# A change to a kernel

A Trainium2 kernel in raw Bass. Each change is traced through the code before it is run; then its result is given, and at the end why.

## The inputs

From the reference program:

~~~python
kernel_name = 'mk_adaln_attn_ffn_d2_seqx_r4_0ed9b6'
~~~

The reference program's inputs, by name, type and shape:

~~~text
x: float32 [4, 512, 512]
fside_BxSxS_0: float32 [4, 512, 512]
cond_512: float32 [4, 128]
L0_cond_w: float32 [512]
L0_cond_u: float32 [512]
L0_attn_Wq: float32 [512, 2048]
L0_attn_Wk: float32 [512, 2048]
L0_attn_Wv: float32 [512, 2048]
L0_attn_Wg: float32 [512, 48]
L0_attn_Wo: float32 [2048, 512]
L0_cond2_w: float32 [512]
L0_cond2_u: float32 [512]
L0_ffn_router_w: float32 [8, 512]
L0_ffn_gate_w: float32 [8, 352, 512]
L0_ffn_up_w: float32 [8, 352, 512]
L0_ffn_down_w: float32 [8, 512, 352]
L1_cond_w: float32 [512]
L1_cond_u: float32 [512]
L1_attn_w_attn: float32 [512, 1536]
L1_attn_b_attn: float32 [1536]
L1_attn_w_proj: float32 [512, 512]
L1_attn_b_proj: float32 [512]
L1_cond2_w: float32 [512]
L1_cond2_u: float32 [512]
L1_ffn_W0: float32 [2048, 512]
L1_ffn_bias0: float32 [2048]
L1_ffn_W1: float32 [512, 2048]
L1_ffn_bias1: float32 [512]
~~~

## The kernel

This version passes the check below. Parts that the changes do not touch are left out, as marked.

~~~python
from contextlib import ExitStack
import numpy as np
import concourse.bass as bass
from concourse import mybir
ALU = mybir.AluOpType
ACT = mybir.ActivationFunctionType
AX = mybir.AxisListType.X
F32 = mybir.dt.float32
F16 = mybir.dt.float16
BF16 = mybir.dt.bfloat16
I32 = mybir.dt.int32
P = 128
B, T, C = 4, 512, 512
CC = C // P
TT = T // P
# ... lines 16 to 26 left out
E, I = 8, 352
KI = (I + P - 1) // P
NT = B * TT
# ... lines 30 to 32 left out
WSCALE = 64.0
class Tally:
    def __init__(self, sem, start=0):
        self.sem, self.n, self.base = sem, start, 0
# ... lines 37 to 47 left out
        self.nc, self.ctx, self.d = nc, ctx, dram
    def sem(self, name):
        return self.nc.alloc_semaphore(name=name)
# ... lines 51 to 53 left out
    nc, ctx = k.nc, k.ctx
    k.ident = ctx.enter_context(nc.sbuf_tensor("ident", [P, P], F32))
    k.ident_b = ctx.enter_context(nc.sbuf_tensor("ident_b", [P, P], BF16))
    k.causal_b = ctx.enter_context(nc.sbuf_tensor("causal_b", [P, P], BF16))
    k.slot = ctx.enter_context(nc.sbuf_tensor("slot", [P, NT], I32))
    k.weight = ctx.enter_context(nc.sbuf_tensor("weight", [P, NT], F32))
# ... lines 60 to 74 left out
    def __init__(self, k, ctx, name, tiles, slots, raws=1, apart=None):
        nc = k.nc
        self.k, self.tiles, self.raws, self.apart = k, tiles, raws, apart
        def sb(n, s):
            return ctx.enter_context(nc.sbuf_tensor(f"{name}_{n}", s, F32))
# ... lines 80 to 87 left out
        self.stored = [k.sem(f"{name}_stored{i}") for i in range(slots)]
        self.loaded = [k.sem(f"{name}_loaded{i}") for i in range(tiles)]
# ... lines 90 to 95 left out
    def act_load(self, act, tile, b, c, units_done):
        src = self.source(b, c)
        if units_done is not None:
            act.wait_ge(self.s["eukv"], units_done)
        act.dma_start(self.kt[tile][:], src).then_inc(self.loaded[tile], 16)
# ... lines 101 to 194 left out
def wkv_setup(k):
    nc, d, ctx = k.nc, k.d, k.ctx
# ... lines 197 to 199 left out
    with ExitStack() as tmp:
        def sb(n, s):
            return tmp.enter_context(nc.sbuf_tensor("ws_" + n, s, F32))
# ... lines 203 to 206 left out
        less, inv = sb("less", [P, B, UNITS]), sb("inv", [P, B, UNITS])
        loaded, act_step, step = k.sem("ws_loaded"), k.sem("ws_act_step"), Tally(k.sem("ws_dve_step"))
        with nc.Block() as block:
            @block.sync
            def _(sp):
                sp.dma_start(wu[:], d["wu"]).then_inc(loaded, 16)
                sp.dma_start(cond[:].rearrange("p b n -> p (b n)"),
                             d["cond"].partition_broadcast(P)).then_inc(loaded, 16)
            @block.scalar
            def _(act):
                act.wait_ge(loaded, 32)
                act.activation(ew[:], wu[:, 0, :], ACT.Exp).then_inc(act_step, 1)
                act.activation(eu[:], wu[:, 1, :], ACT.Exp).then_inc(act_step, 1)
                act.wait_ge(act_step, 2)
                act.activation(dk[:], ew[:], ACT.Exp, scale=-1.0).then_inc(act_step, 1)
                act.wait_ge(step.sem, 1)
                act.activation(tf[:], csum[:], ACT.Sigmoid).then_inc(act_step, 1)
                act.preload_act_table_set("natural_log_exp_and_others")
# ... lines 225 to 248 left out
def layer0_attn(k):
    nc, d = k.nc, k.d
    G = H0 // CC
    with ExitStack() as ctx:
        def sb(n, s, dt=F32):
            return ctx.enter_context(nc.sbuf_tensor("a0_" + n, s, dt))
        zeros = sb("zeros", [P, C])
        wraw = sb("wraw", [P, 3, CC, D0])
        w16 = sb("w16", [P, 2, 2, 3, CC, D0], F16)
# ... lines 258 to 263 left out
        yf = sb("yf", [P, T])
        y16 = sb("y16", [P, 2, CC, T], F16)
# ... lines 266 to 292 left out
        ps = [ctx.enter_context(nc.psum_tensor(f"ps0_s{i}", [P, 512], F32)) for i in range(3)]
        psq = [ctx.enter_context(nc.psum_tensor(f"ps0_q{i}", [P, 512], F32)) for i in range(2)]
        psv = ctx.enter_context(nc.psum_tensor("ps0_v", [P, 512], F32))
        pso = ctx.enter_context(nc.psum_tensor("ps0_o", [P, 512], F32))
# ... lines 297 to 331 left out
        kept = nc.dram_tensor("wqkv0_split", [H0 + 1] + list(w16.shape[:1]) + list(w16.shape[2:]), F16)
# ... lines 333 to 353 left out
        with nc.Block() as block:
# ... lines 355 to 359 left out
                def keep(h, i):
                    dst = kept[bass.ds(h, 1)].rearrange("a p m k c n -> p (a m) k c n")
                    sp.dma_start(dst, w16[:, i]).then_inc(s[f"w_kept{i}"], 16)
# ... lines 363 to 451 left out
                def y_low(c, n):
                    pool.wait_ge(s["yhi"], n + 1)
                    pool.tensor_tensor(ynew(1, c, n), yf[:], ynew(0, c, n), ALU.subtract).then_inc(s["ylo"], 1)
# ... lines 455 to 477 left out
                        pool.sem_inc(s["y_here"], 16)
# ... lines 479 to 520 left out
                def y_log(n):
                    act.wait_ge(s["x_loaded"], n * 16 + 16)
                    if not (isinstance(n, int) and n == 0):
                        act.wait_ge(s["yf"], n)
                    act.activation(sg[:], xc[:], ACT.Exp, scale=-1.0).then_inc(s["sig_step"], 1)
                    act.wait_ge(s["sig_step"], n + 1)
                    act.activation(sg[:], sg[:], ACT.Ln, bias=1.0).then_inc(s["sig"], 1)
                def y_invert(n):
                    act.wait_ge(s["lsum"], n + 1)
                    act.activation(sg[:], sg[:], ACT.Exp, scale=-1.0).then_inc(s["inv"], 1)
                def y_high(c, n):
                    act.wait_ge(s["yf"], n + 1)
                    act.activation(ynew(0, c, n), yf[:], ACT.Copy).then_inc(s["yhi"], 1)
# ... lines 534 to 728 left out
            def _(dve):
                dve.sem_inc(s["acc"], 1)
                def log_sum(n, u):
                    dve.wait_ge(s["sig"], n + 1)
                    dve.wait_ge(wkv.s["ln"], u + 1)
                    guarded_log(dve, sg[:], wkv.nl[0][:, 1, :], sg[:]).then_inc(s["lsum"], 1)
                def condition(n, b, c):
                    dve.wait_ge(s["inv"], n + 1)
                    if not (isinstance(n, int) and n == 0):
                        dve.wait_ge(s["ylo"], n)
                    conditioned(dve, yf[:], wkv.nl[0][:, 0, :], wkv.constant("fomd", b, c * LAYERS),
                                sg[:]).then_inc(s["yf"], 1)
# ... lines 741 to 814 left out
                def group(b, c, first, output_before):
                    u, u1 = group_units(b, c)
                    bn, it = (b + 1) % B, b * CC + c
                    for i in range(G):
# ... lines 819 to 846 left out
                        if i == 1 and not final(b):
                            log_sum((b + 1) * CC + c, u)
# ... lines 849 to 867 stand in the diff
    with ExitStack() as ctx:
        def sb(n, s, dt=F32):
            return ctx.enter_context(nc.sbuf_tensor("mr_" + n, s, dt))
        wr = sb("wr", [P, CC, E])
        xt = sb("xt", [P, 2, CC, T])
# ... lines 873 to 876 left out
        first = sb("first", [P, E])
# ... lines 878 to 903 left out
        x_loaded = [k.sem(f"mr_x_loaded{i}") for i in range(2)]
        nl_loaded = [k.sem(f"mr_nl_loaded{c}") for c in range(CC)]
        with nc.Block() as block:
            @block.sync
            def _(sp):
                sp.dma_start(wr[:], d["router"]).then_inc(s["router"], 16)
                for b in range(B):
                    if b >= 2:
                        sp.wait_ge(s["rows_ps"], (b - 1) * TT)
                    sp.dma_start(xt[:, b % 2], d["x1"][b].rearrange("c p n -> p c n")).then_inc(x_loaded[b % 2], 16)
                    for c in range(CC):
# ... lines 915 to 923 stand in the diff
# ... lines 924 to 991 left out
            def _(dve):
# ... lines 993 to 1042 left out
                dve.tensor_copy(k.slot[:], slotf[:]).then_inc(s["slots"], 1)
                then(dve.tensor_tensor(past, tile_no[:], ends[:].unsqueeze(1).to_broadcast([P, SLOT_TILES, E]),
                                       ALU.is_ge))
# ... lines 1046 to 1052 stand in the diff
            return ctx.enter_context(nc.sbuf_tensor("me_" + n, s, dt))
        xin = sb("xin", [P, 2, C])
        xT = sb("xT", [P, 2, C])
        sg = sb("sg", [P, I])
        gs = sb("gs", [P, I])
# ... lines 1058 to 1063 stand in the diff
        psa = ctx.enter_context(nc.psum_tensor("pse_a", [P, 512], F32))
        psd = ctx.enter_context(nc.psum_tensor("pse_d", [P, 512], F32))
        s = {n: k.sem("me_" + n) for n in (
# ... lines 1067 to 1070 left out
        UNITS = B * CC
# ... lines 1072 to 1077 left out
        with nc.Block() as block:
            @block.sync
            def _(sp):
                def load(j):
                    if j >= 2:
                        sp.wait_ge(s["x_ps"], j - 1)
                    sp.dma_start(xin[:, j % 2, :], d["slot_x"][j * P:(j + 1) * P, :]).then_inc(s[f"x{j % 2}"], 16)
                def store(j):
                    sp.wait_ge(s["y"], j + 1)
# ... lines 1087 to 1092 stand in the diff
                    store(j)
                for i in range(2):
# ... lines 1095 to 1109 stand in the diff
                def turn_x(j):
# ... lines 1111 to 1153 left out
            def _(act):
# ... lines 1155 to 1157 left out
                def sigmoid(j):
# ... lines 1159 to 1165 left out
                    act.activation(sg[:], sg[:], ACT.Exp, scale=-1.0).then_inc(s["sig"], 1)
                def sums(i):
                    u, step = divmod(i, 4)
                    if step == 0 and u + 1 < UNITS:
# ... lines 1170 to 1180 stand in the diff
                take_x(1)
# ... lines 1182 to 1189 left out
            def _(dve):
# ... lines 1191 to 1221 left out
                for j in range(1, SLOT_TILES):
# ... lines 1223 to 1228 left out
                        mul(j)
# ... lines 1230 to 1340 stand in the diff
        bp = sb("bp", [P, CC])
# ... lines 1342 to 1345 left out
        yf = sb("yf", [P, T])
        y16 = sb("y16", [P, 2, CC, T], F16)
# ... lines 1348 to 1362 left out
        ot16 = sb("ot16", [P, 2, CC, T], F16)
        x3 = sb("x3", [P, CC, T])
# ... lines 1365 to 1372 stand in the diff
        PARTS = ((0, 0), (0, 1), (1, 0))
        wkv = Wkv(k, ctx, "wkv3", 1, 1)
        LAYER = 3
        AHEAD = CC + 1
        UNITS = 2 * CC
# ... lines 1378 to 1385 left out
        def cols(t, j, lo=0, hi=None):
            bank, c0 = score_columns(j)
            hi = P * (j + 1) if hi is None else hi
# ... lines 1389 to 1394 stand in the diff
            @block.sync
            def _(sp):
                def xg(b, c, n):
                    x = d["x2"][bass.ds(b, 1), c].rearrange("a p n -> (a p) n")
                    nl = d["numlog"][2, bass.ds(b, 1), c].rearrange("a p m n -> (a p) m n")
                    if not (isinstance(n, int) and n == CC):
# ... lines 1401 to 1410 stand in the diff
                    sp.wait_ge(s["x3"], b * CC + CC)
                    sp.dma_start(dst, x3[:]).then_inc(s["x3_stored"], 16)
                def stack(n, q, kind):
                    sp.wait_ge(s["qk_low"], n * 2 + kind + 1)
# ... lines 1415 to 1419 left out
                def batch(b, first):
                    for q in range(CC):
                        for kind in range(2):
                            stack(b * CC + q + 1, q + 1, kind)
                        bn, cn = chunk_after(b, q, AHEAD + 1)
# ... lines 1425 to 1445 stand in the diff
                store(B - 1)
                sp.wait_ge(s["x3_stored"], 16 * B)
                sp.wait_ge(s["x_loaded"], 32 * (B * CC + AHEAD + 1 - CC))
                sp.wait_ge(s["stacked"], (B * CC + 1) * 16 * 6)
            @block.gpsimd
            def _(pool):
                def y_low(c, n):
                    pool.wait_ge(s["yhi"], n + 1)
                    y = y_of(n)
                    pool.tensor_tensor(y[:, 1, c, :], yf[:], y[:, 0, c, :], ALU.subtract).then_inc(s["ylo"], 1)
                def v_low(n, q):
                    pool.wait_ge(s["vhi"], n + 1)
                    pool.tensor_tensor(v16[:, q % 2, 1], vf[:], v16[:, q % 2, 0], ALU.subtract).then_inc(s["vlo"], 1)
                def qk_low(n, kind):
# ... lines 1460 to 1473 stand in the diff
                        if q % 2 == 0 and (q or not first):
# ... lines 1475 to 1483 stand in the diff
                            wkv.pool_eukv(pool, 0, unit(b, q)[0])
                batch(0, True)
                with pool.Fori(1, B) as b:
# ... lines 1487 to 1489 left out
            def _(act):
# ... lines 1491 to 1497 stand in the diff
                    act.activation(sg[:, side, :], x, ACT.Exp, scale=-1.0).then_inc(s["sig_step"], 1)
                    act.wait_ge(s["sig_step"], n + 1)
                    act.activation(sg[:, side, :], sg[:, side, :], ACT.Ln, bias=1.0).then_inc(s["sig"], 1)
                def y_invert(n, side):
                    act.wait_ge(s["lsum"], n + 1)
                    act.activation(sg[:, side, :], sg[:, side, :], ACT.Exp, scale=-1.0).then_inc(s["inv"], 1)
                def y_high(c, n):
                    act.wait_ge(s["yf"], n + 1)
                    act.activation(y_of(n)[:, 0, c, :], yf[:], ACT.Copy).then_inc(s["yhi"], 1)
# ... lines 1507 to 1531 left out
                def turned_high(h, i):
                    for bank, width in ((0, 512), (1, 512), (2, 256)):
                        act.wait_ge(s["turned"], h * 3 + bank + 1)
                        act.activation(t16[:, i % 2, 0, bank, 0:width], ps[i % 2][bank][:, 0:width],
                                       ACT.Copy).then_inc(s["thi"], 1)
                act.preload_act_table_set("natural_log_exp_and_others")
# ... lines 1538 to 1553 stand in the diff
                        for i in range(HPC):
                            h = b * H1 + (q * HPC + i)
                            if i == 1 and (q or not first):
# ... lines 1557 to 1568 stand in the diff
                                if q % 2:
                                    wkv.act_load(act, 0, *unit_after(b, q)[1], unit_after(b, q)[0])
# ... lines 1571 to 1581 stand in the diff
# ... lines 1582 to 1588 left out
                act.wait_ge(wkv.stored[0], 16 * UNITS)
# ... lines 1590 to 1607 stand in the diff
# ... lines 1608 to 1616 left out
                def turn(h, i):
                    pe.wait_ge(s["expd"], h * TT + TT)
                    for bank, tiles in ((0, (0,)), (1, (1, 3)), (2, (2,))):
                        for m in tiles:
                            _, c0 = turned_columns(m)
                            for j in range(m, TT):
                                mm = pe.transpose(ps[i % 2][bank][:, c0 + (j - m) * P:c0 + (j - m + 1) * P],
                                                  cols(ef[:, i % 2], j, m * P, (m + 1) * P), k.ident[:])
                        mm.then_inc(s["turned"], 1)
# ... lines 1626 to 1631 stand in the diff
# ... lines 1632 to 1642 left out
                def output(co):
                    for c in range(CC):
                        for n, (op, wpart) in enumerate(PARTS):
# ... lines 1646 to 1653 stand in the diff
                project_v(0, 0)
                scores(0, 0, 0)
                def batch(b, first):
                    for q in range(CC):
                        it = b * CC + q
                        qn = (q + 1) % CC
                        for i in range(HPC):
# ... lines 1661 to 1668 stand in the diff
# ... lines 1669 to 1694 left out
                            if i == 1:
# ... lines 1696 to 1699 left out
                                project_qk(it + 1, qn, 1)
# ... lines 1701 to 1706 stand in the diff
# ... lines 1707 to 1719 left out
            def _(dve):
                def numlog(n):
                    return nl0[:, n] if isinstance(n, int) and n < CC else nlc[:]
                def log_sum(n, side):
                    dve.wait_ge(s["sig"], n + 1)
                    if isinstance(n, int) and n < CC:
                        dve.wait_ge(s["first_nl"], 16)
                    guarded_log(dve, sg[:, side, :], numlog(n)[:, 1, :], sg[:, side, :]).then_inc(s["lsum"], 1)
                def condition(n, side, b, c):
                    dve.wait_ge(s["inv"], n + 1)
                    if not (isinstance(n, int) and n == 0):
                        dve.wait_ge(s["ylo"], n)
                    conditioned(dve, yf[:], numlog(n)[:, 0, :], wkv_at(b, c), sg[:, side, :]).then_inc(s["yf"], 1)
# ... lines 1733 to 1766 left out
                def output(b, co):
                    dve.wait_ge(s["proj"], b * CC + co + 1)
                    if co == 0:
# ... lines 1770 to 1789 stand in the diff
                        for i in range(HPC):
# ... lines 1791 to 1800 left out
                            if last_output:
# ... lines 1802 to 1810 stand in the diff
# ... lines 1811 to 1818 left out
                            if i >= 2 and q % 2:
# ... lines 1820 to 1825 stand in the diff
# ... lines 1826 to 1832 left out
def layer1_ffn(k):
    nc, d = k.nc, k.d
    with ExitStack() as ctx:
        def sb(n, s, dt=F32):
            return ctx.enter_context(nc.sbuf_tensor("f_" + n, s, dt))
        NQ = 4
        HN, CN = F // NQ, C // NQ
# ... lines 1840 to 1842 left out
        w1 = sb("w1", [P, 2, NQ, NF, CN], F16)
        b0 = sb("b0", [P, NF])
        b1 = sb("b1", [P, CC])
        xt = sb("xt", [P, 2, CC, T])
        nl = sb("nl", [P, CC, 2, T])
        yf = sb("yf", [P, CC, T])
# ... lines 1849 to 1859 left out
        UNITS = (B - FIRST) * CC
# ... lines 1861 to 1865 left out
        def split_piece(i, part):
            return w0[:, part, i] if i < NQ else w1[:, part, i - NQ]
# ... lines 1868 to 1908 left out
            def _(pool):
                for u in range(UNITS):
                    wkv.pool_prepare(pool, u, u)
                    if u % CC == 0:
                        pool.wait_ge(s["y"], (FIRST + u // CC) * CC)
                    wkv.join(pool, u, 0, 0)
# ... lines 1915 to 2062 left out
    inv = np.float32(1.0) / np.float32(10000.0) ** (np.arange(half, dtype=np.float32) / np.float32(half))
# ... lines 2064 to 2066 left out
    scale = np.float32(D0 ** -0.5)
# ... lines 2068 to 2077 left out
    down = np.zeros((E, KI * P, C), np.float32)
# ... lines 2079 to 2126 left out
~~~

## The check

Each version is built for the chip and then run in the instruction-level simulator with its race detector on. The run must end, and the outputs must be finite and agree with the reference within bounds. A version can fail by a data race, a semaphore race, a deadlock, NaN or inf, wrong values, a read of memory that it has not written, or a refusal by the build. The simulator fills memory that was never written with NaN and refuses most reads of bytes that still belong to an earlier tile.

## Change 1, to the kernel above

~~~diff
--- before.py
+++ after.py
@@ -849,19 +849,24 @@
                 rope(0, 0)
                 rope(0, 1)
                 run(dve, group, lambda: [output(B * CC - 1, co, B * CC) for co in range(CC)])
+EARLY = 6
+EARLY_PIECES = 6
 class ExpertWeights:
     def __init__(self, k, ctx):
         self.gate_up = ctx.enter_context(k.nc.sbuf_tensor("gate_up", [P, E, 2, CC, I], F32))
         self.down = ctx.enter_context(k.nc.sbuf_tensor("down", [P, E, KI, C], F32))
         self.loaded = [k.sem(f"expert_loaded{e}") for e in range(E)]
+        self.d = k.d
+    def load(self, sp, e):
+        sp.dma_start(self.gate_up[:, e], self.d["gate_up"][:, e]).then_inc(self.loaded[e], 16)
+        sp.dma_start(self.down[:, e], self.d["down"][:, e]).then_inc(self.loaded[e], 16)
 def moe_and_attention(k):
-    with ExitStack() as ctx:
-        w = ExpertWeights(k, ctx)
-        moe_route(k, w)
-        moe_experts(k, w)
-    with ExitStack() as ctx:
-        w = Layer1Weights(k, ctx)
-        moe_combine(k, w)
+    with ExitStack() as outer:
+        with ExitStack() as ctx:
+            experts = ExpertWeights(k, ctx)
+            moe_route(k, experts)
+            w = Layer1Weights(k, outer)
+            moe_experts(k, experts, w)
         layer1_attn(k, w)
 def moe_route(k, w):
     nc, d = k.nc, k.d
@@ -915,9 +920,8 @@
                         if b:
                             sp.wait_ge(s["y"], (b - 1) * CC + c + 1)
                         sp.dma_start(nl[:, c], d["numlog"][1, b, c]).then_inc(nl_loaded[c], 16)
-                for e in range(E):
-                    sp.dma_start(w.gate_up[:, e], d["gate_up"][:, e]).then_inc(w.loaded[e], 16)
-                    sp.dma_start(w.down[:, e], d["down"][:, e]).then_inc(w.loaded[e], 16)
+                for e in range(EARLY):
+                    w.load(sp, e)
             @block.gpsimd
             def _(pool):
                 pool.memset(ones[:], 1.0).then_inc(s["const"], 1)
@@ -1046,7 +1050,7 @@
                 then(dve.tensor_reduce(expertf[:], past, AX, ALU.add))
                 then(dve.tensor_scalar(expertf[:], expertf[:], float(E - 1), None, ALU.min))
                 then(dve.tensor_copy(k.tile_expert[:], expertf[:]))
-def moe_experts(k, w):
+def moe_experts(k, w, w1):
     nc, d = k.nc, k.d
     with ExitStack() as ctx:
         def sb(n, s, dt=F32):
@@ -1058,6 +1062,7 @@
         a = sb("a", [P, 2, KI * P])
         aT = sb("aT", [P, KI * P])
         yo = sb("yo", [P, 2, C])
+        raw = sb("raw", [P, CC, P])
         psx = ctx.enter_context(nc.psum_tensor("pse_x", [P, 512], F32))
         psg = ctx.enter_context(nc.psum_tensor("pse_g", [P, 512], F32))
         psu = ctx.enter_context(nc.psum_tensor("pse_u", [P, 512], F32))
@@ -1087,6 +1092,8 @@
                     sp.dma_start(d["slot_y"][j * P:(j + 1) * P, :], yo[:, j % 2, :]).then_inc(s[f"stored{j % 2}"], 16)
                 load(0)
                 load(1)
+                for e in range(EARLY, E):
+                    w.load(sp, e)
                 for j in range(SLOT_TILES):
                     if j + 2 <= SLOT_TILES:
                         load(j + 2)
@@ -1095,15 +1102,21 @@
                     sp.wait_ge(s[f"stored{i}"], 16 * ((SLOT_TILES + 1 - i) // 2))
             @block.gpsimd
             def _(pool):
-                for e in range(E):
+                def ready(e):
                     pool.wait_ge(w.loaded[e], 32)
                     pool.sem_inc(s["experts"], 1)
+                for e in range(EARLY):
+                    ready(e)
                 wkv.pool_ekv(pool, 0, 0)
+                for e in range(EARLY, E):
+                    ready(e)
                 for u in range(UNITS):
                     wkv.pool_eukv(pool, u % 2, u)
                     if u + 1 < UNITS:
                         wkv.pool_ekv(pool, (u + 1) % 2, u + 1)
                     wkv.join(pool, u, u % 2, u // 2)
+                    if u % 2 and u // 2 < EARLY_PIECES:
+                        w1.pool_low(pool, raw, u // 2)
             @block.tensor
             def _(pe):
                 pe.wait_ge(s["a_pad"], 1)
@@ -1170,11 +1183,16 @@
                         wkv.act_prepare(act, (u + 1) % 2, u + 1, (u + 1) // 2 + 1)
                     if step == 1 and u + 2 < UNITS:
                         wkv.act_load(act, u % 2, (u + 2) // CC, (u + 2) % CC, u + 1)
+                    if step == 1 and u % 2 == 0 and 0 < u // 2 < EARLY_PIECES:
+                        w1.act_load(act, raw, u // 2)
+                    if step == 1 and u % 2 and u // 2 < EARLY_PIECES:
+                        w1.act_split(act, raw, u // 2)
                     if step == 3:
                         wkv.act_log(act, u, u % 2, *unit(u), u // 2)
                         wkv.act_store(act, u, u % 2, LAYER, u // CC, u % CC)
                 for tile in range(2):
                     wkv.act_load(act, tile, 0, tile, None)
+                w1.act_load(act, raw, 0)
                 take_x(0)
                 wkv.act_prepare(act, 0, 0, 1)
                 sigmoid(0)
@@ -1230,111 +1248,44 @@
                     out(j - 1)
                 take_a(last)
                 out(last)
-def moe_combine(k, w):
-    nc, d = k.nc, k.d
-    with ExitStack() as ctx:
-        def sb(n, s, dt=F32):
-            return ctx.enter_context(nc.sbuf_tensor("mc_" + n, s, dt))
-        got = sb("got", [P, NT, C])
-        yw = sb("yw", [P, 2, C])
-        xt = sb("xt", [P, 2, CC, T])
-        ps = [ctx.enter_context(nc.psum_tensor(f"psc_{i}", [P, 512], F32)) for i in range(2)]
-        s = {n: k.sem("mc_" + n) for n in ("x0", "x1", "weighted", "turned", "x2", "stored")}
-        gathered = [k.sem(f"mc_gathered{b}") for b in range(B)]
-        with nc.Block() as block:
-            @block.gpsimd
-            def _(pool):
-                for i in range(NT):
-                    pool.indirect_dma_start(got[:, i, :], None, d["slot_y"],
-                                            bass.IndirectOffsetOnAxis(ap=k.slot[:, i:i + 1], axis=0)
-                                            ).then_inc(gathered[i // TT], 16)
-                w.pool_split(pool)
-            @block.scalar
-            def _(act):
-                w.act_split(act)
-            @block.sync
-            def _(sp):
-                for b in range(B):
-                    if b >= 2:
-                        sp.wait_ge(s["stored"], 16 * (b - 1))
-                    sp.dma_start(xt[:, b % 2], d["x1"][b].rearrange("c p n -> p c n")).then_inc(s[f"x{b % 2}"], 16)
-                    if b >= 1:
-                        sp.wait_ge(s["x2"], TT * b)
-                        sp.dma_start(d["x2"][b - 1].rearrange("c p n -> p c n"), xt[:, (b - 1) % 2]).then_inc(s["stored"], 16)
-                sp.wait_ge(s["x2"], TT * B)
-                sp.dma_start(d["x2"][B - 1].rearrange("c p n -> p c n"), xt[:, (B - 1) % 2]).then_inc(s["stored"], 16)
-                sp.wait_ge(s["stored"], 16 * B)
-            @block.tensor
-            def _(pe):
-                for i in range(NT):
-                    pe.wait_ge(s["weighted"], i + 1)
-                    if i >= 2:
-                        pe.wait_ge(s["x2"], i - 1)
-                    for c in range(CC):
-                        mm = pe.transpose(ps[i % 2][:, c * P:(c + 1) * P], yw[:, i % 2, c * P:(c + 1) * P], k.ident[:])
-                    mm.then_inc(s["turned"], 1)
-            @block.vector
-            def _(dve):
-                def weigh(i):
-                    dve.wait_ge(gathered[i // TT], 16 * TT)
-                    if i >= 2:
-                        dve.wait_ge(s["turned"], i - 1)
-                    dve.tensor_scalar(yw[:, i % 2, :], got[:, i, :], k.weight[:, i:i + 1], None,
-                                      ALU.mult).then_inc(s["weighted"], 1)
-                weigh(0)
-                for i in range(NT):
-                    if i + 1 < NT:
-                        weigh(i + 1)
-                    b, t = divmod(i, TT)
-                    if t == 0:
-                        dve.wait_ge(s[f"x{b % 2}"], 16 * (b // 2 + 1))
-                    dve.wait_ge(s["turned"], i + 1)
-                    x = xt[:, b % 2, :, t * P:(t + 1) * P]
-                    dve.tensor_tensor(x, ps[i % 2][:].rearrange("p (c n) -> p c n", c=CC), x, ALU.add).then_inc(s["x2"], 1)
 class Layer1Weights:
+    KINDS = 3
     def __init__(self, k, ctx):
-        def sb(n, s, dt=F32):
-            return ctx.enter_context(k.nc.sbuf_tensor("w1_" + n, s, dt))
         self.k = k
-        self.raw = sb("raw", [P, 2, 3, CC, P])
-        self.w16 = sb("w16", [P, 2, CC, 3, CC, P], F16)
-        self.wp = sb("wp", [P, CC, C])
-        self.wp16 = sb("wp16", [P, 2, CC, C], F16)
-        self.s = {n: k.sem("w1_" + n) for n in ("raw0", "raw1", "w64", "whi", "wlo")}
-    def act_split(self, act):
-        s, d = self.s, self.k.d
-        def load(n):
-            if n < CC:
-                if n >= 2:
-                    act.wait_ge(s["wlo"], n - 1)
-                act.dma_start(self.raw[:, n % 2], d["wqkv1"][n]).then_inc(s[f"raw{n % 2}"], 16)
-        act.dma_start(self.wp[:], d["wp1"]).then_inc(s["raw0"], 16)
-        load(0)
-        load(1)
-        for n in range(CC):
-            act.wait_ge(s[f"raw{n % 2}"], (n // 2 + 1 + (n % 2 == 0)) * 16)
-            src = self.raw[:, n % 2]
-            act.activation(src, src, ACT.Copy, scale=WSCALE).then_inc(s["w64"], 1)
-            act.wait_ge(s["w64"], n + 1)
-            act.activation(self.w16[:, 0, n], src, ACT.Copy).then_inc(s["whi"], 1)
-            load(n + 2)
-        act.activation(self.wp[:], self.wp[:], ACT.Copy, scale=WSCALE).then_inc(s["w64"], 1)
-        act.wait_ge(s["w64"], CC + 1)
-        act.activation(self.wp16[:, 0], self.wp[:], ACT.Copy).then_inc(s["whi"], 1)
-    def pool_split(self, pool):
-        s = self.s
-        for n in range(CC):
-            pool.wait_ge(s["whi"], n + 1)
-            pool.tensor_tensor(self.w16[:, 1, n], self.raw[:, n % 2], self.w16[:, 0, n],
-                               ALU.subtract).then_inc(s["wlo"], 1)
-        pool.wait_ge(s["whi"], CC + 1)
-        pool.tensor_tensor(self.wp16[:, 1], self.wp[:], self.wp16[:, 0], ALU.subtract).then_inc(s["wlo"], 1)
+        self.w16 = []
+        self.s = {n: k.sem("w1_" + n) for n in ("raw", "w64", "whi", "wlo")}
+        for n in range(CC // 2):
+            self.add(ctx, n, "right")
+    def add(self, ctx, n, side):
+        self.w16.append(ctx.enter_context(
+            self.k.nc.sbuf_tensor(f"w1_w16_{n}", [P, 2, self.KINDS, CC, P], F16, side=side)))
+    def part(self, p, part):
+        return self.w16[p // self.KINDS][:, part, p % self.KINDS]
+    def act_load(self, act, raw, p):
+        if p:
+            act.wait_ge(self.s["wlo"], p)
+        act.dma_start(raw[:], self.k.d["wqkv1"][p // self.KINDS][:, p % self.KINDS]).then_inc(self.s["raw"], 16)
+    def act_split(self, act, raw, p):
+        act.wait_ge(self.s["raw"], p * 16 + 16)
+        act.activation(raw[:], raw[:], ACT.Copy, scale=WSCALE).then_inc(self.s["w64"], 1)
+        act.wait_ge(self.s["w64"], p + 1)
+        act.activation(self.part(p, 0), raw[:], ACT.Copy).then_inc(self.s["whi"], 1)
+    def pool_low(self, pool, raw, p):
+        pool.wait_ge(self.s["whi"], p + 1)
+        pool.tensor_tensor(self.part(p, 1), raw[:], self.part(p, 0), ALU.subtract).then_inc(self.s["wlo"], 1)
 def layer1_attn(k, w):
     nc, d = k.nc, k.d
     with ExitStack() as ctx:
         def sb(n, s, dt=F32):
             return ctx.enter_context(nc.sbuf_tensor("a1_" + n, s, dt))
-        w16, wp16 = w.w16, w.wp16
+        for n in range(CC // 2, CC):
+            w.add(ctx, n, "left")
+        w16 = w.w16
+        wp16 = sb("wp16", [P, 2, CC, C], F16)
+        raw = sb("raw", [P, CC, P])
+        wp_raw = raw[:].rearrange("p c n -> p (c n)")
+        got = sb("got", [P, 2 * TT, C])
+        xm = sb("xm", [P, CC, T])
         bqk = sb("bqk", [P, 3, CC])
         bq = sb("bq", [P, CC])
         bv = sb("bv", [P, C])
@@ -1365,8 +1316,10 @@
         ps = [[ctx.enter_context(nc.psum_tensor(f"ps1_{a}{i}", [P, 512], F32)) for i in range(3)] for a in range(2)]
         pso = ctx.enter_context(nc.psum_tensor("ps1_o", [P, 512], F32))
         psp = ctx.enter_context(nc.psum_tensor("ps1_p", [P, 512], F32))
+        gathered = [k.sem(f"a1_gathered{b}") for b in range(B)]
         s = {n: k.sem("a1_" + n) for n in (
-            "fixed", "biased", "first_x", "first_nl", "x_loaded", "sig_step", "sig", "lsum", "inv", "yf", "yhi", "ylo", "y_here",
+            "x1_first", "x1_here", "weighted", "moved", "x2", "x2_stored", "wp_raw", "wp64", "wp_hi", "wp_lo",
+            "fixed", "biased", "first_nl", "x_loaded", "sig_step", "sig", "lsum", "inv", "yf", "yhi", "ylo", "y_here",
             "bq", "qproj", "q", "q_hi", "kproj", "k", "k_hi", "qk_low", "parts_out", "stacked", "vproj", "vf", "vhi", "vlo", "scores", "nmax", "expd",
             "turned", "thi", "tlo", "pv", "rsum", "o", "ot_ps", "ot_hi", "ot_lo", "proj", "x3", "x3_loaded", "x3_stored")}
         SCALE = float(np.float32(1.0) / np.sqrt(np.float32(D1)))
@@ -1389,6 +1342,14 @@
             return t[bank][:, c0 + lo:c0 + hi] if isinstance(t, list) else t[:, bank, c0 + lo:c0 + hi]
         def chunk_after(b, q, n):
             return (b + (q + n) // CC) % B, (q + n) % CC
+        def pieces(q):
+            first = EARLY_PIECES + 3 * q
+            return range(first, min(first + 3, CC * w.KINDS + CC))
+        def bank_of(i):
+            return ps[1][i % 2] if i < 2 * TT else pso
+        def x2_tile(i):
+            b, t = divmod(i, TT)
+            return (xm if b else x3)[:, :, t * P:(t + 1) * P]
         def y_of(n):
             return y16 if isinstance(n, int) and n < CC else ynext
         with nc.Block() as block:
@@ -1401,10 +1362,16 @@
                         sp.wait_ge(s["yf"], n)
                     sp.dma_start(xc[:], x).then_inc(s["x_loaded"], 16)
                     sp.dma_start(nlc[:], nl).then_inc(s["x_loaded"], 16)
+                def keep(b):
+                    sp.wait_ge(s["x2"], b * TT + TT)
+                    sp.dma_start(d["x2"][b].rearrange("c p n -> p c n"), (xm if b else x3)[:]).then_inc(s["x2_stored"], 16)
+                def take_x1(b):
+                    if b >= 2:
+                        sp.wait_ge(s["x2_stored"], b * 16)
+                    sp.dma_start(xm[:], d["x1"][b].rearrange("c p n -> p c n")).then_inc(s["x1_here"], 16)
                 def residual(b):
                     x = d["x2"][bass.ds(b, 1)].rearrange("a c p n -> p (a c) n")
-                    if not isinstance(b, int):
-                        sp.wait_ge(s["x3_stored"], b * 16)
+                    sp.wait_ge(s["x3_stored"], b * 16)
                     sp.dma_start(x3[:], x).then_inc(s["x3_loaded"], 16)
                 def store(b):
                     dst = d["x3"][bass.ds(b, 1)].rearrange("a c p n -> p (a c) n")
@@ -1425,21 +1392,30 @@
                         xg(bn, cn, b * CC + q + (AHEAD + 1))
                         if q == 0 and not first:
                             store(b - 1)
-                        if q == 1:
+                        if first and q < 2:
+                            keep(q + 2)
+                            if q == 0:
+                                take_x1(3)
+                        if q == 1 and not first:
                             residual(b)
                         if q == 2:
                             sp.wait_ge(s["vproj"], b * CC + CC)
                             sp.wait_ge(s["ylo"], b * CC + 2 * CC)
                             sp.dma_start(y16[:], ynext[:]).then_inc(s["y_here"], 16)
-                sp.dma_start(x3[:], d["x2"][0].rearrange("c p n -> p c n")).then_inc(s["first_x"], 16)
+                sp.dma_start(x3[:], d["x1"][0].rearrange("c p n -> p c n")).then_inc(s["x1_first"], 16)
+                take_x1(1)
                 sp.dma_start(nl0[:], d["numlog"][2, 0].rearrange("c p m n -> p c m n")).then_inc(s["first_nl"], 16)
                 sp.dma_start(bqk[:], d["bqkv1"]).then_inc(s["fixed"], 16)
                 sp.dma_start(bv[:], d["bv1"].partition_broadcast(P)).then_inc(s["fixed"], 16)
                 sp.dma_start(bp[:], d["bp1"]).then_inc(s["fixed"], 16)
+                keep(0)
+                keep(1)
+                sp.wait_ge(s["x2_stored"], 32)
                 xg(1, 0, CC)
-                xg(1, 1, CC + 1)
+                take_x1(2)
                 for kind in range(2):
                     stack(0, 0, kind)
+                xg(1, 1, CC + 1)
                 batch(0, True)
                 with sp.Fori(1, B) as b:
                     batch(b, False)
@@ -1460,14 +1436,31 @@
                     pool.wait_ge(s["k_hi" if kind else "q_hi"], n + 1)
                     pool.tensor_tensor(qk16[:, kind, 1], qkf[:, kind], qk16[:, kind, 0],
                                        ALU.subtract).then_inc(s["qk_low"], 1)
+                def gather(i):
+                    if i >= 2 * TT:
+                        pool.wait_ge(s["moved"], i - 2 * TT + 1)
+                    pool.indirect_dma_start(got[:, i % (2 * TT), :], None, d["slot_y"],
+                                            bass.IndirectOffsetOnAxis(ap=k.slot[:, i:i + 1], axis=0)
+                                            ).then_inc(gathered[i // TT], 16)
+                def wp_low(c):
+                    pool.wait_ge(s["wp_hi"], c + 1)
+                    pool.tensor_tensor(wp16[:, 1, c], wp_raw, wp16[:, 0, c], ALU.subtract).then_inc(s["wp_lo"], 1)
+                def low_piece(p):
+                    if p < CC * w.KINDS:
+                        w.pool_low(pool, raw, p)
+                    else:
+                        wp_low(p - CC * w.KINDS)
+                for i in range(2 * TT):
+                    gather(i)
                 for n in range(CC):
                     y_low(n, n)
+                    gather(2 * TT + n)
                 pool.wait_ge(s["ylo"], CC)
                 pool.sem_inc(s["y_here"], 16)
-                y_low(0, CC)
                 qk_low(0, 0)
                 qk_low(0, 1)
                 v_low(0, 0)
+                y_low(0, CC)
                 def batch(b, first):
                     for q in range(CC):
                         it = b * CC + q
@@ -1475,9 +1468,15 @@
                             before = unit_before(b, q)[0]
                             wkv.join(pool, before, 0, before)
                         qk_low(it + 1, 0)
+                        if first and q == 0:
+                            for i in range(3 * TT, 4 * TT):
+                                gather(i)
                         if q % 2 == 0:
                             wkv.pool_ekv(pool, 0, unit(b, q)[0])
                         qk_low(it + 1, 1)
+                        if first:
+                            for p in pieces(q):
+                                low_piece(p)
                         y_low(chunk_after(0, q, AHEAD)[1], it + AHEAD)
                         v_low(it + 1, q + 1)
                         if q % 2 == 0:
@@ -1491,7 +1490,7 @@
                 def y_log(n, side):
                     if isinstance(n, int) and n < CC:
                         x = x3[:, n, :]
-                        act.wait_ge(s["first_x"], 16)
+                        act.wait_ge(s["x2"], TT)
                     else:
                         x = xc[:]
                         act.wait_ge(s["x_loaded"], n * 32 - 32 * (CC - 1))
@@ -1538,16 +1537,38 @@
                 wkv.act_load(act, 0, 0, 0, None)
                 y_log(0, 0)
                 wkv.act_prepare(act, 0, 0, 1)
-                for n in range(CC + 1):
-                    if n < CC:
+                def load_piece(p):
+                    if p < CC * w.KINDS:
+                        w.act_load(act, raw, p)
+                    elif p < CC * w.KINDS + CC:
+                        c = p - CC * w.KINDS
+                        act.wait_ge(w.s["wlo"], CC * w.KINDS)
+                        if c:
+                            act.wait_ge(s["wp_lo"], c)
+                        act.dma_start(wp_raw, d["wp1"][:, c]).then_inc(s["wp_raw"], 16)
+                def split_piece(p):
+                    if p < CC * w.KINDS:
+                        w.act_split(act, raw, p)
+                    else:
+                        c = p - CC * w.KINDS
+                        act.wait_ge(s["wp_raw"], c * 16 + 16)
+                        act.activation(wp_raw, wp_raw, ACT.Copy, scale=WSCALE).then_inc(s["wp64"], 1)
+                        act.wait_ge(s["wp64"], c + 1)
+                        act.activation(wp16[:, 0, c], wp_raw, ACT.Copy).then_inc(s["wp_hi"], 1)
+                for n in range(CC):
+                    if n + 1 < CC:
                         y_log(n + 1, (n + 1) % 2)
                     y_invert(n, n % 2)
-                    y_high(n % CC, n)
+                    y_high(n, n)
+                load_piece(EARLY_PIECES)
                 act.wait_ge(s["bq"], 1)
                 take_q(0, 0)
                 take_k(0, 0)
                 v_high(0, 0)
+                y_log(CC, 0)
                 exps(0, 0)
+                y_invert(CC, 0)
+                y_high(0, CC)
                 def batch(b, first):
                     for q in range(CC):
                         it = b * CC + q
@@ -1557,12 +1578,17 @@
                                 ot_high(it - 1, (q - 1) % CC)
                             turned_high(h, i)
                             exps(h + 1, i + 1)
+                            late = first and q == 0
                             if i == 0:
-                                y_log(it + AHEAD, (q + AHEAD) % 2)
+                                if not late:
+                                    y_log(it + AHEAD, (q + AHEAD) % 2)
                                 take_q(it + 1, (q + 1) % CC)
                             if i == 1:
                                 take_k(it + 1, (q + 1) % CC)
-                                y_invert(it + AHEAD, (q + AHEAD) % 2)
+                                if late:
+                                    y_log(it + AHEAD, (q + AHEAD) % 2)
+                                else:
+                                    y_invert(it + AHEAD, (q + AHEAD) % 2)
                                 if q % 2 == 0 and (q or not first):
                                     before, (ub, uc) = unit_before(b, q)
                                     wkv.act_log(act, before, 0, ub, column(uc), before)
@@ -1571,11 +1597,20 @@
                             if i == 2:
                                 if q == CC - 1:
                                     act.wait_ge(s["y_here"], b * 16 + 32)
-                                y_high((q + AHEAD) % CC, it + AHEAD)
+                                if late:
+                                    y_invert(it + AHEAD, (q + AHEAD) % 2)
+                                else:
+                                    y_high((q + AHEAD) % CC, it + AHEAD)
                                 v_high(it + 1, q + 1)
                                 if q % 2 == 0 and (q or not first):
                                     before, (ub, uc) = unit_before(b, q)
                                     wkv.act_store(act, before, 0, LAYER, ub, uc)
+                            if i == 3 and late:
+                                y_high(AHEAD % CC, AHEAD)
+                            if first and i < len(pieces(q)):
+                                split_piece(pieces(q)[i])
+                            if first and i and i - 1 < len(pieces(q)):
+                                load_piece(pieces(q)[i - 1] + 1)
                             if i == 3 and q % 2:
                                 after = unit_after(b, q)[0]
                                 wkv.act_prepare(act, 0, after, after + 1)
@@ -1590,18 +1625,33 @@
                 act.wait_ge(wkv.loaded[0], 16 * (UNITS + 1))
             @block.tensor
             def _(pe):
+                def move(i):
+                    pe.wait_ge(s["weighted"], i + 1)
+                    if i >= 2 * TT:
+                        pe.wait_ge(s["o"], i - 2 * TT)
+                    elif i >= 2:
+                        pe.wait_ge(s["x2"], i - 1)
+                    for c in range(CC):
+                        mm = pe.transpose(bank_of(i)[:, c * P:(c + 1) * P], got[:, i % (2 * TT), c * P:(c + 1) * P], k.ident[:])
+                    mm.then_inc(s["moved"], 1)
                 def project_qk(n, q, kind):
+                    if isinstance(n, int) and CC // 2 <= n < CC:
+                        pe.wait_ge(w.s["wlo"], n * w.KINDS + kind + 1)
                     for c in range(CC):
+                        if isinstance(n, int) and n + kind == 0:
+                            pe.wait_ge(s["ylo"], c + 1)
                         for m, (yp, wpart) in enumerate(PARTS):
-                            mm = pe.matmul(psp[:], w16[:, wpart, q, kind, c, :], y16[:, yp, c, :],
+                            mm = pe.matmul(psp[:], w16[q][:, wpart, kind, c, :], y16[:, yp, c, :],
                                            start=c + m == 0, stop=c == CC - 1 and m == 2)
                     mm.then_inc(s["kproj" if kind else "qproj"], 1)
                 def project_v(n, q):
+                    if isinstance(n, int) and CC // 2 <= n < CC:
+                        pe.wait_ge(w.s["wlo"], n * w.KINDS + 3)
                     for t in range(TT):
                         for c in range(CC):
                             for m, (yp, wpart) in enumerate(PARTS):
                                 mm = pe.matmul(psp[:, t * P:(t + 1) * P], y16[:, yp, c, t * P:(t + 1) * P],
-                                               w16[:, wpart, q, 2, c, :], start=c + m == 0,
+                                               w16[q][:, wpart, 2, c, :], start=c + m == 0,
                                                stop=c == CC - 1 and m == 2)
                     mm.then_inc(s["vproj"], 1)
                 def scores(h, q, i):
@@ -1626,6 +1676,8 @@
                 def values(h, q, i):
                     if not (isinstance(h, int) and h == 0):
                         pe.wait_ge(s["o"], h)
+                    if isinstance(h, int) and h < 2 * TT:
+                        pe.wait_ge(s["x2"], 2 * TT + h + 1)
                     for j in range(TT):
                         for m in range(j + 1):
                             bank, c0 = turned_columns(m)
@@ -1646,8 +1698,10 @@
                             mm = pe.matmul(psp[:], wp16[:, wpart, c, co * P:(co + 1) * P], ot16[:, op, c, :],
                                            start=c + n == 0, stop=c == CC - 1 and n == 2)
                     mm.then_inc(s["proj"], 1)
+                for i in range(2 * TT):
+                    move(i)
+                project_qk(0, 0, 0)
                 pe.wait_ge(s["y_here"], 16)
-                project_qk(0, 0, 0)
                 pe.wait_ge(s["q"], 1)
                 project_qk(0, 0, 1)
                 pe.wait_ge(s["k"], 1)
@@ -1661,8 +1715,11 @@
                             h = b * H1 + (q * HPC + i)
                             last_output = i == 3 and q == 0 and not first
                             if last_output:
+                                pe.wait_ge(s["wp_lo"], CC)
                                 pe.wait_ge(s["vf"], it + 2)
                                 output(0)
+                            if first and h == 0:
+                                pe.wait_ge(s["x2"], 2 * TT)
                             pe.wait_ge(s["tlo"], h * 3)
                             if i < HPC - 1:
                                 if i == 0:
@@ -1701,6 +1758,8 @@
                             if i == 2:
                                 pe.wait_ge(s["k"], it + 2)
                                 project_v(it + 1, qn)
+                            if first and h < 2 * TT:
+                                move(2 * TT + h)
                             if last_output:
                                 pe.wait_ge(s["x3"], (b - 1) * CC + 3)
                                 output(3)
@@ -1770,20 +1829,46 @@
                         dve.wait_ge(s["biased"], b * 2 + 2)
                     dve.scalar_tensor_tensor(out=x3[:, co, :], in0=psp[:], scalar=1.0 / WSCALE,
                                              in1=x3[:, co, :], op0=ALU.mult, op1=ALU.add).then_inc(s["x3"], 1)
+                def weigh(i):
+                    dve.wait_ge(gathered[i // TT], 16 * TT)
+                    dve.tensor_scalar(got[:, i % (2 * TT), :], got[:, i % (2 * TT), :], k.weight[:, i:i + 1], None,
+                                      ALU.mult).then_inc(s["weighted"], 1)
+                def add_moved(i):
+                    dve.wait_ge(s["moved"], i + 1)
+                    if i % TT == 0:
+                        if i < TT:
+                            dve.wait_ge(s["x1_first"], 16)
+                        else:
+                            dve.wait_ge(s["x1_here"], 16 * (i // TT))
+                    x = x2_tile(i)
+                    dve.tensor_tensor(x, bank_of(i)[:].rearrange("p (c n) -> p c n", c=CC), x, ALU.add).then_inc(s["x2"], 1)
                 def add_bias(b, first):
-                    dve.wait_ge(s["x3_loaded"], b * 16 + 16)
+                    if isinstance(b, int):
+                        dve.wait_ge(s["x2"], TT)
+                        dve.wait_ge(s["x2_stored"], 16)
+                    else:
+                        dve.wait_ge(s["x3_loaded"], b * 16)
                     for co in range(first, first + 2):
                         i = dve.tensor_scalar(x3[:, co, :], x3[:, co, :], bp[:, co:co + 1], None, ALU.add)
                     i.then_inc(s["biased"], 1)
-                log_sum(0, 0)
-                for n in range(CC + 1):
-                    if n < CC:
-                        log_sum(n + 1, (n + 1) % 2)
-                    condition(n, n % 2, n // CC, n % CC)
                 dve.wait_ge(s["fixed"], 48)
                 dve.tensor_scalar(bq[:], bqk[:, 0, :], SCALE, None, ALU.mult).then_inc(s["bq"], 1)
+                weigh(0)
+                for i in range(TT):
+                    weigh(i + 1)
+                    add_moved(i)
+                log_sum(0, 0)
+                for n in range(CC):
+                    if n + 1 < CC:
+                        log_sum(n + 1, (n + 1) % 2)
+                    if TT + n + 1 < 2 * TT:
+                        weigh(TT + n + 1)
+                    add_moved(TT + n)
+                    condition(n, n % 2, 0, n)
                 take_v(0, 0)
+                log_sum(CC, 0)
                 maxima(0, 0)
+                condition(CC, 0, 1, 0)
                 def batch(b, first):
                     for q in range(CC):
                         it = b * CC + q
@@ -1802,9 +1887,10 @@
                                 output(b - 1, 2)
                             if i or q or not first:
                                 out(h - 1, q if i else q + 1, (i - 1) % HPC)
-                            if i == 0:
+                            late = first and q == 0
+                            if i == late:
                                 log_sum(it + AHEAD, (q + AHEAD) % 2)
-                            if i == 1:
+                            if i == 1 + late:
                                 condition(it + AHEAD, (q + AHEAD) % 2, *chunk_after(b, q, AHEAD))
                             u, (ub, uc) = unit(b, q)
                             if i == 1 and q % 2 == 0:
@@ -1820,6 +1906,9 @@
                                 wkv.dve_backward(dve, u, ub, column(uc), i - 2)
                             if last_output:
                                 output(b - 1, 3)
+                            if first and h < 2 * TT:
+                                weigh(2 * TT + h)
+                                add_moved(2 * TT + h)
                             if i == 3:
                                 if q >= 2:
                                     add_bias(b, (q - 2) * 2)
~~~

### Trace

1. The hunks in order.
 - `ExpertWeights` gains `load`. `moe_and_attention` drops `moe_combine` and opens `Layer1Weights(k, outer)` after `moe_route`.
 - `moe_route` loads experts 0 to 5. `moe_experts` loads 6 and 7, gains `raw` [P,4,128] F32, and splits pieces 0 to 5 with `w1_raw`, `w1_w64`, `w1_whi`, `w1_wlo`.
 - `Layer1Weights` holds `w1_w16_0` and `w1_w16_1` on side "right", and `layer1_attn` adds `_2` and `_3` on "left".
 - `layer1_attn` takes over the combine: `got` [P,8,C], `xm`, `raw`, `wp16`, banks `ps[1][0]`, `ps[1][1]`, `pso`, and semaphores `moved`, `weighted`, `x2`, `x2_stored`, `x1_first`, `x1_here`, `wp_*`.
 - Chunk CC (batch 1, chunk 0) and the first trip's y work are moved later. `residual` and `add_bias` change for b = 0.

2. Space in `moe_experts`, per partition. `gate_up` is 8*2*4*352*4 = 90112 bytes and `down` is 8*3*512*4 = 49152, together 139264. Each `w1_w16_n` is 2*3*4*128*2 = 6144, so two take 12288. `raw` adds 2048. `slot` and `weight` are small. The remaining Wkv tiles are in omitted lines, so the total cannot be formed. In `layer1_attn` the old `w1_` tiles took 12288 + 24576 + 8192 + 8192 = 53248. The new set is 24576 + 8192 + 2048 + `got` 16384 + `xm` 8192 = 59392, a growth of 6144. The full total is also hidden.

3. Pieces in the experts phase. ACT issues load(0) before the loop. At step 1, u = 0, the load guard `0 < u // 2` is false. At u = 1, split(0) waits raw 16. At u = 2, load(1) waits `wlo` 1. Pool at u = 1 runs `pool_low(0)` after join(1), waiting `whi` 1. Does join(1) depend on an ACT step after load(1)? `act_log` and `act_store` for u = 1 stand at step 3 of u = 1, before u = 2 step 1. The order closes unless join waits for later work. For u = 11, piece 5 is split, and UNITS = 16, so all six are made. The scaled `raw` write is waited on by `w64` p+1 and the subtraction reads it after `whi`. The next load waits `wlo` p. The last `whi` and `wlo` are consumed by Pool itself. The block's end separates it from attention.

4. Pieces in attention. `pieces(0)` is 6 to 8, `pieces(1)` 9 to 11, `pieces(2)` 12 to 14, and `pieces(3)` is `range(15, 16)`, piece 15. Total is 12 + 4 = 16. ACT runs `load_piece(6)` first, which waits `wlo` 6, already met. At q = 0: i=0 split(6); i=1 split(7), which stands before `load_piece(pieces(q)[0] + 1)` = load(7). Is that an ACT deadlock? The split line `if first and i < len(pieces(q)): split_piece(pieces(q)[i])` comes first in program order, and at i = 1 it runs `act_split(raw, 7)`, which waits `raw` at 7*16+16 = 128. Loads issued by then number 0 to 6, giving 7*16 = 112.

5. Test of step 4's count: could another instruction issue load 7 before split(7)? At i = 0 the second line is `if first and i and i - 1 < len(pieces(q))`, and `i` is 0, so no load. At i = 1 the split line is evaluated first and the load line after it. `w1.act_load` in experts covers p = 0 to 5 (`u // 2 < EARLY_PIECES`, with piece 0 before the loop). `load_piece(EARLY_PIECES)` covers 6. No other printed line increments `w1_raw`. The semaphore is created once in `Layer1Weights.__init__` and each load adds 16, so its maximum before split(7) is 112.

6. Does an ACT wait hold back its own later DMA issue? `act.wait_ge(self.s["raw"], p * 16 + 16)` and `act.dma_start(raw[:], ...)` are both in the `_(act)` program. The wait for 128 is on the same in-order stream that would issue the seventh-index load.7. The rest, briefly. `x2_stored`: SP waits 32 before `take_x1(2)`, so `keep(0)` and `keep(1)` have landed by then. `add_bias(0)` waits 16, but DVE has already met `x1_here` 32 in `add_moved(8)`, which follows that 32. Both stores are therefore complete when `x3` is rewritten. `x1_here` loads are separated by `x2_stored` waits, so 16, 32 and 48 each name one load. `got` slots: gathers 8 to 15 wait `moved` 1 to 8, each after the transpose that read the slot.

8. Banks. `move(i)` for i = 2 to 7 waits `x2` i-1, which frees `ps[1][i % 2]`. For i = 8 it waits `o` 0 and uses `pso`; `values(0)` waits `x2` 9, so the add has read the bank. The first batch-0 use of `ps[1]` waits `x2` 8. DVE's prologue is able to supply this, since `add_moved(7)` stands before `condition(3)`. The prologue reaches the batch with no wait of the kind found in step 4: `y_log(0)` waits `x2` 4 and chunk CC waits its load only after `take_q`, `take_k` and `v_high`.

9. Consequence of step 4. ACT stops at q = 0, i = 1, before issuing load 7. The same iteration's `turned_high` and `exps(2)` are already issued, but `turned_high(2)` never comes. Pool passes `pool_low(6)`, then stops at `whi` 8 for piece 7. PE stops too once the high parts cease. Nothing outside ACT can raise `w1_raw`. Even had ACT issued load 7 elsewhere, it would need `wlo` 7, which Pool gives after `whi` 7; that side is sound, and only the split-before-load order is not.

10. Weighing. The hidden SBUF totals leave a possible build refusal, but no printed line shows one. The certain fault is the ACT stream waiting for `w1_raw` 128 with 112 as the most that can arrive, on every schedule and with no competing fault found earlier. The forecast is a deadlock in batch 0, q = 0, i = 1.

Verdict before the run: it deadlocks (chance of passing: 4 in 100).

### Result

The version deadlocked.

~~~text
DeadlockException: Deadlock detected!
simulate(): machine quiescent with 23 timeline(s) still parked — deadlock:
  core 0 I-14697: parked on SemWait { wait: SyncWait { sync_type: semaphore, id: 194, ant_name: Some("a1_yf"), wait_mode: sem_ge_imm, wait_value: Some(6), wait_reg: None }, receive_overhead_ns: 0 }
  core 0 I-15037: parked on SemWait { wait: SyncWait { sync_type: semaphore, id: 137, ant_name: Some("w1_whi"), wait_mode: sem_ge_imm, wait_value: Some(8), wait_reg: None }, receive_overhead_ns: 35 }
  core 0 I-15309: parked on SemWait { wait: SyncWait { sync_type: semaphore, id: 135, ant_name: Some("w1_raw"), wait_mode: sem_ge_imm, wait_value: Some(128), wait_reg: None }, receive_overhead_ns: 8 }
[cut]
~~~

## Trying a fix

Step 4 found this fault, and step 5 its count. The message's `w1_raw` wait for 128 is ACT in split(7), with 112 arrived. `w1_whi` 8 is Pool in `pool_low(7)`; `a1_yf` 6 is SP's `xg` for chunk 6. Each load must precede its split in ACT's order.

~~~diff
--- before.py
+++ after.py
@@ -1608,8 +1608,8 @@
                             if i == 3 and late:
                                 y_high(AHEAD % CC, AHEAD)
+                            if first and i and i - 1 < len(pieces(q)):
+                                load_piece(pieces(q)[i - 1] + 1)
                             if first and i < len(pieces(q)):
                                 split_piece(pieces(q)[i])
-                            if first and i and i - 1 < len(pieces(q)):
-                                load_piece(pieces(q)[i - 1] + 1)
                             if i == 3 and q % 2:
                                 after = unit_after(b, q)[0]
~~~

Load 7 now precedes split(7). It waits `wlo` 7, which Pool gives after split(6) at i = 0 and the key part from `take_k`, already issued at i = 1. Loads 8 to 15 follow the same order, and load 16 is skipped. Risks are the hidden waits in `join` and `pool_ekv`, and `add_bias` waiting for `x2_stored` 16 although two stores may complete in either order. Passing is likelier than not. Chance of passing: 77 in 100.

The patched version passed the check.

The run confirms that the swap cures the deadlock, and `add_bias` waiting for `x2_stored` 16 drew no report; the patched version was not run on a chip. That wait was no real risk, as step 7 had shown: DVE meets `x1_here` 32 in `add_moved(8)` first, and SP issues `take_x1(2)` only after `x2_stored` 32, so both stores have landed. The patch adds no wait, but at i = 1 and i = 2 a piece's load and split now stand back to back in ACT's order; loads 9, 12 and 15 are issued at i = 3 and split in the next trip of q. The doubt about `join` and `pool_ekv` rested on left-out lines. The experts phase already loads before it splits, so no other printed place needs mending.

## Why change 1 failed

The rule, from the code, is that an in-order stream cannot pass a wait fed only by its own later instruction. Before the change, the old `act_split` issued `load(0)` and `load(1)` ahead of its loop, and `load(n + 2)` two pieces ahead of its split. A chip would hang too: the Trainium skill's page on debugging hangs lists unsatisfiable semaphore waits as a cause.

The trace in hindsight. The forecast of a deadlock was right, and by the right cause; steps 4 to 6 decided it. Step 9's "that side is sound, and only the split-before-load order is not" is borne out: exchanging the two pairs of lines was enough. The place matters, since the load stays after `take_k`, on which Pool's `qk_low(it + 1, 1)` depends before it reaches `low_piece`. Step 3's "The last `whi` and `wlo` are consumed by Pool itself" is false for `wlo`: Pool raises it, and ACT's `load_piece(6)` waits for `wlo` 6, as step 4 itself says. Step 3 on join, and step 9 on PE's stop, rest on left-out or cut lines. The result shows that the build accepted the kernel, which closes step 2's doubt about space.

To carry over. When a chunked load, split and subtract pipeline is woven into another loop, write out each engine's order for the first trip with the semaphore totals, and check that no wait needs, directly or through another engine, an instruction that stands later in its own order. When a load is moved earlier, recheck what the other engine must pass before it raises the count that the load waits for.
